# A change to a kernel

A Trainium2 kernel in raw Bass. Each change is traced through the code before it is run; then its result is given, and at the end why.

## The inputs

From the reference program:

~~~python
kernel_name = 'mk_adaln_d1_jaxref_r4_4f21b8'
~~~

The reference program's inputs, by name, type and shape:

~~~text
L0_attn_x: float32 [4, 1024, 256]
L0_attn_ln_gamma: float32 [256]
L0_attn_ln_beta: float32 [256]
L0_attn_q_gamma: float32 [64]
L0_attn_k_gamma: float32 [64]
L0_attn_w_q: float32 [256, 256]
L0_attn_w_k: float32 [256, 256]
L0_attn_w_v: float32 [256, 256]
L0_attn_w_o: float32 [256, 256]
L0_attn_b_o: float32 [256]
L0_ffn_wqkv: float32 [2, 256, 1536]
L0_ffn_q_scale: float32 [2, 64]
L0_ffn_k_scale: float32 [2, 64]
L0_ffn_wo: float32 [2, 512, 256]
L0_ffn_ln_g: float32 [2, 256]
L0_ffn_ln_b: float32 [2, 256]
L0_ffn_w1: float32 [2, 256, 1364]
L0_ffn_b1: float32 [2, 1364]
L0_ffn_w2: float32 [2, 682, 256]
L0_ffn_b2: float32 [2, 256]
L0_c: float32 [4, 256]
L0_wmod: float32 [256, 1536]
~~~

## The kernel

This version passes the check below. Parts that the changes do not touch are left out, as marked.

~~~python
from contextlib import ExitStack
import numpy as np
import concourse.bass as bass
from concourse import mybir
F32 = mybir.dt.float32
F32R = mybir.dt.float32r
U32 = mybir.dt.uint32
I32 = mybir.dt.int32
ALU = mybir.AluOpType
ACT = mybir.ActivationFunctionType
AX = mybir.AxisListType.X
P = 128
B, N, D = 4, 1024, 256
NT = N // P
KC = D // P
GH, HD = 4, 64
# ... lines 17 to 21 left out
LH = 8
INNER = LH * HD
PAIRS = LH // 2
HID = D * 4 * 2 // 3
NL = 2
NC = -(-HID // P)
CS = [HID // NC + (j < HID % NC) for j in range(NC)]
CO = [sum(CS[:j]) for j in range(NC)]
# ... lines 30 to 33 left out
QUAD = 4
GROUPS = NL * B * NT // QUAD
GL = GROUPS // NL
UNITS = GROUPS * QUAD
UL = UNITS // NL
ROUNDS = QUAD * PAIRS
HC = 2 * NC
# ... lines 41 to 44 left out
    def __init__(self, eng, sem, per_turn=0):
        self.eng, self.sem, self.per_turn, self.turn, self.n = eng, sem, per_turn, 0, 0
# ... lines 47 to 62 left out
def setup_block(nc, io, scratch, w, cols):
    with ExitStack() as ctx:
# ... lines 65 to 82 left out
        loaded = sem("loaded")
# ... lines 84 to 100 left out
        def _(sp):
            with nc.allow_non_contiguous_dma(reason="1024 words of c, transposed"):
                for k in range(KC):
                    sp.dma_start(c_t[:, k, :], io["c"].rearrange("b (k p) -> k p b", k=KC)[k]).then_inc(loaded, 16)
            sp.dma_start(wmod[:, :, :], io["wmod"].rearrange("(k p) n -> p k n", k=KC)).then_inc(loaded, 16)
            for i, name in enumerate(("wq", "wk", "wv", "wo")):
                sp.dma_start(raw[:, i, :, :], io[name].rearrange("(o p) n -> p o n", o=KC)).then_inc(loaded_w, 16)
            sp.dma_start(w["ident"][:, :], io["ident"]).then_inc(loaded_w, 16)
            for i, name in enumerate(("q_gamma", "k_gamma")):
                with nc.allow_non_contiguous_dma(reason="feature columns of the gains of q and k"):
                    for e in range(2):
                        sp.dma_start(w["g"][HD * e:HD * e + HD, i:i + 1], io[name].rearrange("(p a) -> p a", a=1)).then_inc(loaded_w, 16)
            sp.dma_start(w["bo"][:, :], io["bo"].unsqueeze(0).to_broadcast([P, D])).then_inc(loaded_w, 16)
            with nc.allow_non_contiguous_dma(reason="feature columns of the layer norm's gain and bias"):
                for i, name in enumerate(("ln_gamma", "ln_beta")):
                    sp.dma_start(w["ln"][:, i, :], io[name].rearrange("(k p) -> p k", k=KC)).then_inc(loaded_w, 16)
            sp.wait_ge(const_set, 2)
            for i, name in enumerate(("lg", "lb")):
                sp.dma_start(par[4 * i:4 * i + 4, :], io[name].rearrange("l (k p) -> (l k) p", k=KC)).then_inc(loaded_p, 16)
            for i in range(4):
                r, row = 8 + NC * i, io["b1"].rearrange("l (g n) -> (l g) n", g=2)[i]
                sp.dma_start(par[r:r + NF, 0:CS[0]], row[0:CO[NF]].rearrange("(c p) -> c p", c=NF)).then_inc(loaded_p, 16)
                sp.dma_start(par[r + NF:r + NC, 0:CS[-1]], row[CO[NF]:HID].rearrange("(c p) -> c p", c=NC - NF)).then_inc(loaded_p, 16)
            for l in range(2):
                sp.dma_start(raw1[:, l, :, :], io["w1"][l].rearrange("(k p) n -> p k n", k=KC)).then_inc(loaded_1, 16)
# ... lines 126 to 133 left out
        def _(act):
            act.wait_ge(loaded, 48)
            act.activation(c_exp[:, :, :], c_t[:, :, :], ACT.Exp, scale=-1.0).then_inc(exp_done, 1)
# ... lines 137 to 169 left out
        def _(dve):
# ... lines 171 to 173 left out
            dve.wait_ge(loaded, 48)
# ... lines 175 to 219 left out
        self.eng, self.level = eng, {}
    def wait_ge(self, sem, n):
        if self.level.get(id(sem), 0) < n:
            self.level[id(sem)] = n
            self.eng.wait_ge(sem, n)
# ... lines 225 to 248 left out
def attention_block(nc, io, scratch, w):
    with ExitStack() as ctx:
# ... lines 251 to 402 left out
        def _(eng):
# ... lines 404 to 453 left out
            def project(kind, i, ps):
                if kind == "xt":
                    n, k = divmod(i, KC)
                    t.wait_ge(xn_ready, 4 * n + 4)
                    for a in range(4):
                        last = eng.transpose(ps[:, P * a:P * a + P], x[:, n % 3, a, P * k:P * k + P], ident[:, :])
                elif kind == "qk":
                    n, a = divmod(i, 4)
                    t.wait_ge(xlo_ready, 2 * n + 2)
                    c = slice(P * a, P * a + P)
                    last = split3(eng, ps, [(x_hi[:, k, c], x_lo[:, k, c]) for k in range(KC)],
                                  [(hi[:, k, 0:A_QW], lo[:, k, 0:A_QW]) for k in range(KC)])
                elif kind == "v":
                    for e in range(2):
                        c = slice(P * (2 * (i % 2) + e), P * (2 * (i % 2) + e) + P)
                        last = split3(eng, ps[:, D * e:D * e + D], [(x_hi[:, k, c], x_lo[:, k, c]) for k in range(KC)],
                                      [(hi[:, k, A_QW:A_QW + D], lo[:, k, A_QW:A_QW + D]) for k in range(KC)])
                elif kind == "qt":
                    h, m = divmod(i, 4)
                    t.wait_ge(qn_ready, 4 * h + 4)
                    c = (D if m % 2 == 0 else 0) + P * (m // 2)
                    for a in range(4):
                        last = eng.transpose(ps[:, P * a:P * a + P], qk[:, (4 * h + a) % 8, c:c + P], ident[:, :])
                elif kind == "mx":
                    t.wait_ge(mxp_ready, i + 1)
                    last = eng.transpose(ps[:, 0:P], mxp[:, i % 2, :], ident[:, :])
                else:
                    b, a = i // 4, i % 4 // 2
                    t.wait_ge(y_ready, 4 * b + 3 + a)
                    for e in range(2):
                        c = slice(P * (2 * (i % 2) + e), P * (2 * (i % 2) + e) + P)
                        last = split3(eng, ps[:, D * e:D * e + D], [(y_hi[:, 2 * p + a, c], y_lo[:, 2 * p + a, c]) for p in range(2)],
                                      [(hi[:, p, 3 * D:4 * D], lo[:, p, 3 * D:4 * D]) for p in range(2)])
                last.then_inc(done[kind], 1)
# ... lines 488 to 505 left out
        def _(eng):
# ... lines 507 to 519 left out
            def evict(kind, i):
# ... lines 521 to 523 left out
                if kind == "xt":
# ... lines 525 to 527 left out
                    eng.activation(x_hi[:, k, :], ps, ACT.Identity, scale=ln[:, 0, k:k + 1], bias=ln[:, 1, k:k + 1]).then_inc(xhi_ready, 1)
# ... lines 529 to 541 left out
                elif kind == "v":
                    n, a = divmod(i, 2)
                    if n >= A_VR:
                        b, e = divmod(n - A_VR, 2)
                        t.wait_ge(pv_done, NT * (4 * b + 3) + 4 * e + 4)
                    eng.copy(v[:, n % A_VR, 2 * a:2 * a + 2, :], ps.rearrange("p (a d) -> p a d", a=2)).then_inc(v_ready, 1)
                else:
# ... lines 549 to 552 left out
                    else:
                        eng.activation(qt_place(i)[0], ps, ACT.Identity, scale=g[:, 2:3]).then_inc(th_ready, 1)
            def apply(c, col, what, ready):
                t.wait_ge(chain_ready, chains(c))
                eng.activation(what, what, ACT.Identity, scale=cr[:, c % 2, col:col + 1], bias=nmr[:, c % 2, col:col + 1]).then_inc(ready, 1)
            for n, j, R in ticks():
# ... lines 559 to 563 left out
                if at == NT - 1 and 0 <= U < A_UNITS:
                    t.wait_ge(pv_done, NT * (U + 1))
# ... lines 566 to 588 left out
        def _(eng):
# ... lines 590 to 596 left out
            eng.tensor_copy(one_r[:, :].rearrange("p (a d) -> p a d", a=2), one[:, :].unsqueeze(1).to_broadcast([P, 2, HD])).then_inc(preset, 1)
# ... lines 598 to 633 left out
            def evict(kind, i):
# ... lines 635 to 652 left out
                elif kind == "mx":
                    if i >= 2:
                        t.wait_ge(done["s"], NT * (i - 1))
                    eng.tensor_tensor(mrow[:, i % 2, :].rearrange("p (t n) -> p t n", t=4), ps[:, 0:P].unsqueeze(1).to_broadcast([P, 4, P]),
                                      blk[:, :, :], ALU.mult).then_inc(m_ready, 1)
                else:
# ... lines 659 to 661 left out
                    eng.tensor_tensor(ps, ps, ga[:, b % 2, :].unsqueeze(1).to_broadcast([P, 2, D]), ALU.mult).then_inc(t_ready, 1)
# ... lines 663 to 686 left out
            for n, j, R in ticks():
# ... lines 688 to 701 left out
                if j in (6, 7, 8, 9) and 0 <= n < A_HALVES:
# ... lines 703 to 705 left out
                    eng.tensor_reduce(ss[:, j - 6, :], scr[:, u % 2, :].rearrange("p (g d) -> p g d", d=HD), AX, ALU.add).then_inc(scr_used, 1)
# ... lines 707 to 721 left out
                if n == A_HALVES + 5 and j in (3, 7):
# ... lines 723 to 728 left out
                    eng.tensor_tensor(what, what, m3[:, 0, :].unsqueeze(1).to_broadcast([P, 2, D]), ALU.add).then_inc(h0v_ready, 1)
# ... lines 730 to 732 left out
        def _(eng):
# ... lines 734 to 736 left out
            for n, j, R in ticks():
# ... lines 738 to 774 left out
                if odd == 0 and 0 <= b < B and j in (2, 3, 5, 7):
                    i = 4 * b + (2, 3, 5, 7).index(j)
                    if not h0_last(i):
# ... lines 778 to 782 left out
                        eng.tensor_tensor(what, what, m3[:, 0, :].unsqueeze(1).to_broadcast([P, 2, D]), ALU.add).then_inc(h0_ready, 1)
        @block.sync
        def _(eng):
# ... lines 786 to 788 left out
            def load_x(h):
                if h >= 3:
                    t.wait_ge(done["xt"], 2 * (h - 3) + 2)
                eng.dma_start(x[:, h % 3, :, :], tokens(io["x"], h // 2, A_QW * (h % 2), 4)).then_inc(x_loaded[h % 3], 16)
            def load_rows(what, b, first, count, loaded):
                eng.dma_start(what, scratch["mod"][b:b + 1, D * first:D * (first + count)].to_broadcast([P, D * count])).then_inc(loaded, 16)
# ... lines 795 to 799 left out
            for n, j, R in ticks():
# ... lines 801 to 812 left out
                if odd == 0 and 0 <= b < B:
# ... lines 814 to 817 left out
                    if j in (2, 3, 11, 14):
# ... lines 819 to 823 left out
                        eng.dma_start(xr[:, i % 2, :, :], tokens(io["x"], b, 2 * P * (i % 4), 2)).then_inc(xr_loaded[i % 2], 16)
                if b == B - 1 and odd == 0 and j == 4:
                    t.wait_ge(done["xt"], 2 * (2 * B - 3) + 2)
                    for i in range(4 * B - 2, 4 * B):
                        eng.dma_start(xr_at(i), tokens(io["x"], b, 2 * P * (i % 4), 2)).then_inc(xe_loaded, 16)
# ... lines 829 to 851 left out
        before = self.holder.get(bank)
# ... lines 853 to 862 left out
def layers_block(nc, io, scratch, out, ident, cols):
    with ExitStack() as ctx:
# ... lines 865 to 871 left out
        w2 = [sb(f"w2_{s}", [P, NC, D], F32R) for s in ("hi", "lo")]
        scales = sb("scales", [P, 4, HD])
        tab = sb("tab", [P, NT, 4, HD])
# ... lines 875 to 881 left out
        t1 = sb("t1", [P, 2, 2 * LH, HD])
# ... lines 883 to 924 left out
        tab_ready = sem("tab_ready")
        wq_loaded, wo_loaded, w1_loaded, w2_loaded = (sem(f"{n}_loaded") for n in ("wq", "wo", "w1", "w2"))
        wq_hi, wo_hi, w1_hi, w2_hi = (sem(f"{n}_split") for n in ("wq", "wo", "w1", "w2"))
        wq_ready, wo_ready, w1_ready, w2_ready = (sem(f"{n}_ready") for n in ("wq", "wo", "w1", "w2"))
        piece_loaded = sem("piece_loaded")
# ... lines 930 to 990 left out
        AT_2 = [pt[:, i, :, :].rearrange("p c n -> p (c n)") for i in range(2)] + pieces[3:4]
# ... lines 992 to 994 left out
        def _(eng):
# ... lines 996 to 1002 left out
            def qkv(n, a):
# ... lines 1004 to 1006 left out
                w.wait_ge(wq_ready, KC if n < UL else KC + 2 * 3)
# ... lines 1008 to 1010 left out
            def qk_transpose(n):
                rows = t1[:, n % 2, :, :].rearrange("p h d -> p (h d)")
                for kind, c in (("q_t", 0), ("k_t", INNER)):
                    ps = fill(w, kind, n, "T")
                    w.wait_ge(rot_ready, n + 1)
                    for j in range(PAIRS):
                        last = eng.transpose(ps[:, P * j:P * j + P], rows[:, c + P * j:c + P * j + P], ident[:, :])
                    last.then_inc(done[kind][0], 1)
            def scores(n, c):
# ... lines 1020 to 1023 left out
                for e in range(2):
                    rows = slice(HD * e, HD * e + HD)
# ... lines 1026 to 1037 left out
            def values(n, c):
# ... lines 1039 to 1043 left out
                for e in range(2):
                    q = HD * (2 * c + e)
                    for v, s in enumerate(slots_of(n)):
                        last = eng.matmul(banks["O"][HD * e:HD * e + HD, P * c:P * c + P], vt[:, s, q:q + HD], pt[:, R % 2, 2 * e + v, :],
                                          start=(v == 0), stop=(v == windows(n) - 1))
                last.then_inc(pv_done, 1)
            def project(n):
                ps = fill(w, "wo", n, "T")
                w.wait_ge(o_ready, n + 1)
                w.wait_ge(wo_ready, 1 if n < UL else 3)
                split3(eng, ps[:, 0:D], [(o_hi[:, n % 2, c, :], o_lo[:, n % 2, c, :]) for c in range(PAIRS)],
                       [(wo[0][:, c, :], wo[1][:, c, :]) for c in range(PAIRS)]).then_inc(done["wo"][0], 1)
# ... lines 1056 to 1061 left out
            def hidden(m):
                q, j = divmod(m, NC)
                for kind, a, e in (("g", HID, 0), ("a", 0, 1)):
                    ps = fill(w, kind, m, f"A{2 * (m % 2) + e}")
                    w.wait_ge(f_ready, 2 * q + 2)
                    w.wait_ge(w1_ready, KC if m < HC * GL else KC + 6)
                    c = slice(CO[j] + a, CO[j] + a + CS[j])
                    split3(eng, ps[0:CS[j], 0:2 * P], [(w1[0][:, k, c], w1[1][:, k, c]) for k in range(KC)],
                           [(f_hi[:, q % 2, k, :], f_lo[:, q % 2, k, :]) for k in range(KC)]).then_inc(done[kind][0], 1)
            def outputs(m):
                q, j = divmod(m, NC)
# ... lines 1073 to 1079 stand in the diff
                    c = slice(P * i, P * i + P)
                    eng.matmul(ps, u_hi[0:n, s, c], w2[0][0:n, j, :], start=(j == 0 and i == 0), stop=False, skip_group_check=True)
                    eng.matmul(ps, u_hi[0:n, s, c], w2[1][0:n, j, :], start=False, stop=False, skip_group_check=True)
                    last = eng.matmul(ps, u_lo[0:n, s, c], w2[0][0:n, j, :], start=False, stop=(j == NC - 1), skip_group_check=True)
                last.then_inc(w2_done, 1)
            h_transpose(0), h_transpose(1)
            for g in range(-1, GROUPS + 1):
                first, following, m0 = QUAD * g, QUAD * (g + 1), HC * g
                if g == GROUPS:
                    for j in range(NC):
                        outputs(HC * (g - 1) + NC + j)
                    break
                if g >= 0:
                    for r in range(0, EARLY, 2):
                        if r >= 4:
                            p_transpose(*head(first, r - 4)), p_transpose(*head(first, r - 3))
                        scores(*head(first, r)), scores(*head(first, r + 1))
# ... lines 1097 to 1106 stand in the diff
                            values(*head(first, r - 4)), values(*head(first, r - 3))
                for k in range(SLOTS):
                    ahead = following < UNITS
                    r = EARLY + 2 * k
                    if g >= 0 and k < 4:
                        p_transpose(*head(first, r - 4)), p_transpose(*head(first, r - 3))
                    if g >= 0 and k < 2:
                        scores(*head(first, r)), scores(*head(first, r + 1))
# ... lines 1115 to 1122 stand in the diff
                            h_transpose(following + 1)
                        if k < 4:
                            values(*head(first, r - 4)), values(*head(first, r - 3))
                    if k in (4, 7) and ahead:
                        h_transpose(following + 1 + k // 3)
# ... lines 1128 to 1131 left out
                    if k in (10, 11) and ahead:
                        qk_transpose(following + k - 10)
# ... lines 1134 to 1136 left out
        def _(eng):
# ... lines 1138 to 1166 left out
            def exps(n, c):
# ... lines 1168 to 1170 left out
                for e in range(2):
                    w.wait_ge(sm_ready, 2 * R + e + 1)
                    row = sm[:, R % SS, e, 0:P * windows(n)]
                    eng.activation(row, row, ACT.Exp, bias=nb[:, R % SS, e:e + 1], scale=-1.0,
                                   accum_out=rsum[:, R % SS, e:e + 1]).then_inc(ex_ready, 1)
            def pt_out(n, c):
# ... lines 1177 to 1179 left out
                if n >= QUAD * (GL + 1):
                    w.wait_ge(w2_ready, 2 + 3)
# ... lines 1182 to 1196 left out
            def gelu(m):
# ... lines 1198 to 1201 left out
                if m >= HC * (GL - 1):
                    w.wait_ge(wq_ready, KC + 6)
                if m >= HC * GL:
                    w.wait_ge(w1_ready, KC + 6)
                c = 8 + 2 * NC * (m // (HC * GL)) + NC + j
                eng.activation(ge[0:CS[j], m % 2, :], ps[0:CS[j], 0:2 * P], ACT.Gelu, bias=cols[0:CS[j], c:c + 1]).then_inc(ge_ready, 1)
            def u_split(m):
# ... lines 1209 to 1212 left out
                eng.copy(u_hi[0:CS[j], m % US, :], up[0:CS[j], m % 3, :]).then_inc(uhi_ready, 1)
# ... lines 1214 to 1217 left out
            def first_w2_wo():
                w.wait_ge(w2_loaded, 32)
                eng.copy(w2[0][0:CS[0], 0:NF, :], raw_2[0:CS[0], 0:NF, :]).then_inc(w2_hi, 1)
                eng.copy(w2[0][0:CS[-1], NF:NC, :], raw_2[0:CS[-1], NF:NC, :]).then_inc(w2_hi, 1)
                w.wait_ge(wo_loaded, 16)
                eng.copy(wo[0][:, :, :].rearrange("p c n -> p (c n)"), raw_o).then_inc(wo_hi, 1)
            def first_w1():
                w.wait_ge(w1_loaded, 32)
                for k in range(KC):
                    eng.activation(w1[0][:, k, :], raw_1[k][:, 0:2 * HID], ACT.Copy, scale=cols[:, k:k + 1]).then_inc(w1_hi, 1)
            def piece_q(i):
                w.wait_ge(piece_loaded, 16 * (4 if i < 4 else 6))
# ... lines 1230 to 1232 left out
            def piece_o(i):
                w.wait_ge(piece_loaded, 16 * 10)
                filled(w, "wo", UL - 1)
                eng.copy(wo[0][:, 2 * i:2 * i + 2, :].rearrange("p c n -> p (c n)"), AT_O[i]).then_inc(wo_hi, 1)
            def piece_1(i):
                w.wait_ge(piece_loaded, 16 * (10 if i < 2 else 14))
                filled(w, "a", HC * GL - 1)
                k, s = divmod(i, 3)
# ... lines 1241 to 1247 stand in the diff
            first_wqkv()
            h_out(0), h_out(1)
            for g in range(-1, GROUPS):
                first, following, m0 = QUAD * g, QUAD * (g + 1), HC * g
                ahead = following < UNITS
                if g >= 0:
                    for r in range(EARLY):
# ... lines 1255 to 1261 left out
                        if r == 10 and ahead:
                            h_out(following)
                        if g == GL - 1:
                            for i in W_Q.get(r, ()):
                                piece_q(i)
                        if g == GL:
# ... lines 1268 to 1271 left out
                for k in range(SLOTS):
# ... lines 1273 to 1278 left out
                    if k < HC and ahead:
                        qkv_out(following + k // 3, k % 3)
# ... lines 1281 to 1288 stand in the diff
                        h_out(following + 1 + k // 3)
                    if k in (2, 5, 10, 12) and ahead:
                        squares(following + k // 3 - k // 10)
# ... lines 1292 to 1297 left out
                    if k in (11, 12) and ahead:
                        qk_out(following + k - 11)
# ... lines 1300 to 1303 left out
                if g >= 0:
                    u_split(m0 + HC - 1)
        @block.vector
        def _(eng):
# ... lines 1308 to 1317 left out
            def norms(q, also=None):
                w.wait_ge(sq_used, 2 * q + 2)
                n = 4 * LH
                link.done(eng.tensor_scalar(ss[:, q % 2, 0:n], ss[:, q % 2, 0:n], NORM_EPS ** 2, None, ALU.max))
                if also is not None:
                    j = 2 * (also % 2)
                    link.done(eng.tensor_scalar(ss[:, q % 2, n:n + 2], mv[:, j:j + 2, 1], LN_EPS, None, ALU.add))
# ... lines 1325 to 1334 stand in the diff
            def minima(n, c):
                R = PAIRS * n + c
                filled(w, "s", R)
                w.wait_ge(par_loaded, 16 * 3)
                w.wait_ge(w2_ready, 2)
# ... lines 1340 to 1357 left out
            def residual(n):
                ps = filled(w, "wo", n)
                x = xs[:, n % XS, 0:3:2, :]
                eng.tensor_tensor(x, ps[:, 0:D].rearrange("p (c n) -> p c n", c=2), x, ALU.add).then_inc(x1_ready, 1)
# ... lines 1362 to 1366 left out
            def deviation(q):
                j = 2 * (q % 2)
                link(eng.tensor_scalar(var[:, :], mv[:, j:j + 2, 1], LN_EPS, None, ALU.add))
# ... lines 1370 to 1376 stand in the diff
                    if n >= 2:
                        filled(w, "x_t", n - 2)
                    eng.tensor_scalar(xn[:, n % 2, :].rearrange("p (c n) -> p c n", c=2), xs[:, n % XS, 0:2, :],
                                      mv[:, n % QUAD, 0:1], scale[:, n % 2:n % 2 + 1], ALU.subtract, ALU.mult).then_inc(xn_ready, 1)
# ... lines 1381 to 1385 left out
            def up_out(m):
# ... lines 1387 to 1389 left out
                if m >= HC * (GL - 1):
                    w.wait_ge(wq_ready, KC + 6)
                if m >= HC * GL:
# ... lines 1393 to 1395 left out
                c = 8 + 2 * NC * (m // (HC * GL)) + j
                eng.scalar_tensor_tensor(out=up[0:CS[j], m % 3, :], in0=ps[0:CS[j], 0:2 * P], scalar=cols[0:CS[j], c:c + 1],
                                         in1=ge[0:CS[j], m % 2, :], op0=ALU.add, op1=ALU.mult).then_inc(up_ready, 1)
            def u_split(m):
                j = m % NC
                w.wait_ge(uhi_ready, m + 1)
                eng.tensor_tensor(u_lo[0:CS[j], m % US, :], up[0:CS[j], m % 3, :], u_hi[0:CS[j], m % US, :].bitcast(F32),
                                  ALU.subtract).then_inc(u_ready, 1)
            def y_out(q):
                ps = filled(w, "y", q)
                w.wait_ge(xb_ready, 2 * q + 2)
                y = yb[:, 2 * (q % 2):2 * (q % 2) + 2, :].rearrange("p a d -> p (a d)")
                eng.tensor_tensor(y, ps[:, :], y, ALU.add).then_inc(y_ready, 1)
            def first_wqkv():
                for k in range(KC):
                    w.wait_ge(wq_hi, k + 1)
                    eng.tensor_tensor(wqkv[1][:, k, :], raw_q[:, k, :], wqkv[0][:, k, :].bitcast(F32), ALU.subtract).then_inc(wq_ready, 1)
# ... lines 1413 to 1425 left out
            for g in range(-1, GROUPS + 1):
                first, following, m0 = QUAD * g, QUAD * (g + 1), HC * g
                ahead = following < UNITS
                if g == GROUPS:
                    u_split(m0 - 1)
                    y_out(2 * g - 2), y_out(2 * g - 1)
                    break
                if g >= 0:
# ... lines 1434 to 1441 stand in the diff
                        if r == 0 and g >= 1:
# ... lines 1443 to 1452 stand in the diff
                            h_split(following)
                        if g == GL:
                            for i in W_1.get(r - 1, ()):
                                piece_1(i)
                for k in range(SLOTS):
                    r = EARLY + 2 * k
                    if k in (5, 8) and ahead:
                        h_split(following + 2 + (k - 5) // 3)
                    if g >= 0:
# ... lines 1462 to 1467 left out
                        if k == 0:
                            residual(first + 1)
                            if ahead:
                                h_split(following + 1)
# ... lines 1472 to 1479 left out
                        if k == 4:
                            residual(first + 2)
                    if k >= 5 and g >= 0:
                        up_out(m0 + k - 5)
                    if k >= 6 and g >= 0:
# ... lines 1485 to 1493 stand in the diff
                                deviation(first // 2 + 1)
                                layer_norm(first // 2 + 1, rs)
                    if k == 7 and ahead:
                        norms(following // 2, also=first // 2 + 1 if g >= 0 else None)
                        if g >= 0:
                            layer_norm(first // 2 + 1, rn[:, (following // 2) % 2, 4 * LH:4 * LH + 2])
                    if k == 9 and g >= 0:
                        f_split(first + 2), f_split(first + 3)
# ... lines 1502 to 1508 stand in the diff
                    up_out(m0 + HC - 1)
                    u_split(m0 + HC - 2)
# ... lines 1511 to 1520 stand in the diff
                H2 = HD // 2
# ... lines 1522 to 1528 stand in the diff
                    eng.tensor_tensor(dst[:, :, :, lo:lo + H2], src[:, :, :, hi:hi + H2],
                                      table[:, :, 1, lo:lo + H2].unsqueeze(2).to_broadcast([P, 2, LH, H2]),
# ... lines 1531 to 1533 left out
                eng.tensor_tensor(t1[:, n % 2].rearrange("p (a h) d -> p a h d", a=2), src,
                                  table[:, :, 0, :].unsqueeze(2).to_broadcast([P, 2, LH, HD]), ALU.mult).then_inc(trig_ready, 1)
            def probabilities(n, c):
# ... lines 1537 to 1539 left out
                eng.tensor_tensor(row, row, rinv[:, R % SS, :].unsqueeze(2).to_broadcast([P, 2, P * windows(n)]), ALU.mult).then_inc(pn_ready, 1)
# ... lines 1541 to 1546 left out
            def finish(n):
# ... lines 1548 to 1551 left out
                w.wait_ge(gate_loaded, 16 * (i // NT + 1))
# ... lines 1553 to 1556 left out
            def first_w2_wo():
                w.wait_ge(w2_hi, 2)
                eng.tensor_tensor(w2[1][0:CS[0], 0:NF, :], raw_2[0:CS[0], 0:NF, :], w2[0][0:CS[0], 0:NF, :].bitcast(F32),
                                  ALU.subtract).then_inc(w2_ready, 1)
                eng.tensor_tensor(w2[1][0:CS[-1], NF:NC, :], raw_2[0:CS[-1], NF:NC, :], w2[0][0:CS[-1], NF:NC, :].bitcast(F32),
                                  ALU.subtract).then_inc(w2_ready, 1)
# ... lines 1563 to 1565 left out
            def piece_q(i):
# ... lines 1567 to 1569 left out
                eng.tensor_tensor(wqkv[1][:, k, c], AT_Q[i], wqkv[0][:, k, c].bitcast(F32), ALU.subtract).then_inc(wq_ready, 1)
# ... lines 1571 to 1573 left out
                                  wo[0][:, 2 * i:2 * i + 2, :].rearrange("p c n -> p (c n)").bitcast(F32), ALU.subtract).then_inc(wo_ready, 1)
            def piece_2(i):
                w.wait_ge(w2_hi, 2 + i + 1)
# ... lines 1577 to 1583 stand in the diff
                if g == GROUPS:
                    for n in range(first - QUAD, first):
                        finish(n)
                    break
                if g >= 0:
                    for r in range(EARLY):
                        if r >= 2 and r % 2 == 0:
                            probabilities(*head(first, r - 2)), probabilities(*head(first, r - 1))
                        if r in (2, 6) and g >= 1:
# ... lines 1593 to 1598 stand in the diff
                        if g == GL:
                            for i in W_O.get(r, ()):
                                piece_o(i)
                for k in range(SLOTS):
# ... lines 1603 to 1614 stand in the diff
                        first_w2_wo()
        @block.sync
        def _(eng):
            w = Once(eng)
            def load(n):
# ... lines 1620 to 1629 left out
                src = scratch["x"][l, b]
                eng.dma_start(xs[:, s, 0:3:2, :], src[t * P + 1:t * P + P + 1, :].rearrange("p (c n) -> p c n", c=2)).then_inc(xs_loaded[s], 16)
                eng.dma_start(xs[:, s, 1, :], src[t * P:t * P + P, P:D]).then_inc(xs_loaded[s], 16)
# ... lines 1633 to 1643 left out
            def load_base(n):
# ... lines 1645 to 1650 left out
                else:
                    w.wait_ge(w2_ready, 2 + 3)
                if t == 0:
                    if b:
                        w.wait_ge(gy_ready, i)
                    eng.dma_start(gate[:, :], scratch["gate"][b:b + 1, :].to_broadcast([P, D])).then_inc(gate_loaded, 16)
                eng.dma_start(base[:, n % 2, :], scratch["base"][b, t * P:t * P + P, :]).then_inc(base_loaded[n % 2], 16)
            def store(n):
                l, b, t = place(n)
                if l == 0:
                    w.wait_ge(y_ready, n // 2 + 1)
                    dst = scratch["x"][1, b, t * P + 1:t * P + P + 1, :]
                else:
# ... lines 1664 to 1678 stand in the diff
                for i in range(6):
                    if i == 4:
                        w.wait_ge(wq_ready, KC + 2)
                    k, s = divmod(i, 3)
                    take(AT_Q[i], io["wqkv"][1, P * k:P * k + P, 512 * s:512 * s + 512])
            def take_1(i):
                k, s = divmod(i, 3)
                take(AT_1[i][:, 0:W1C[s].stop - W1C[s].start], io["w1"][1, P * k:P * k + P, W1C[s]])
            def take_rest():
                w.wait_ge(u_ready, HC * GL)
                filled(w, "x_t", UL - 1)
                w.wait_ge(wq_ready, KC + 6)
                for i in range(2):
                    take(AT_O[i].rearrange("p (c n) -> p c n", c=2), io["f_wo"][1, 2 * P * i:2 * P * i + 2 * P, :].rearrange("(c p) n -> p c n", c=2))
                take_1(0), take_1(1)
                w.wait_ge(wo_ready, 3)
# ... lines 1695 to 1711 stand in the diff
            eng.dma_start(raw_o.rearrange("p (c n) -> p c n", c=PAIRS), io["f_wo"][0].rearrange("(c p) n -> p c n", c=PAIRS)).then_inc(wo_loaded, 16)
            for k in range(KC):
                eng.dma_start(raw_1[k][:, 0:2 * HID], io["w1"][0, P * k:P * k + P, :]).then_inc(w1_loaded, 16)
            eng.dma_start(mask[:, :, :], io["mask"]).then_inc(par_loaded, 16)
            for l in range(NL):
                eng.dma_start(b2[:, l, :], io["b2"][l:l + 1, :].to_broadcast([P, D])).then_inc(par_loaded, 16)
            for g in range(GROUPS):
                first, following = QUAD * g, QUAD * (g + 1)
                ahead = following < UNITS
                def quarter(i):
                    if ahead:
                        load(following + i)
                if g == 0:
                    top(0)
                quarter(0)
# ... lines 1727 to 1746 stand in the diff
            store(UNITS - 2), store(UNITS - 1)
            for j in range(QUAD):
                w.wait_ge(y_stored[j], 16 * GROUPS)
def constants():
    f32 = np.float32
    half = np.arange(0, HD, 2, dtype=f32)
    pos = np.arange(N, dtype=f32)
    freqs = pos[:, None] * (f32(1.0) / f32(10000.0) ** (half / f32(HD)))
    xbase = (half + f32(0.4 * HD)) / f32(1.4 * HD)
    scale = xbase[None, :] ** ((pos[:, None] - N // 2) / f32(P // 2))
    cos, sin = np.cos(freqs), np.sin(freqs)
    tabs = [np.concatenate(t, axis=-1) for f in (scale, 1.0 / scale)
            for t in ((cos * f, cos * f), (-sin * f, sin * f))]
    tabs[0], tabs[1] = -QK_SCALE * tabs[0], -QK_SCALE * tabs[1]
    rope = np.stack(tabs, axis=1).reshape(NT, P, 4, HD)
    q, k = np.arange(P)[:, None], np.arange(P)[None, :]
    own = np.where(k <= q, 0.0, BIG)
    before = np.where(k >= q, 0.0, BIG)
# ... lines 1765 to 1767 left out
def build(nc, io, out, kind="Internal"):
    def dram(name, shape):
        return nc.dram_tensor(name, shape, F32, kind=kind).ap() if kind != "Internal" else nc.dram_tensor(name, shape, F32).ap()
# ... lines 1771 to 1776 left out
    with ExitStack() as ctx:
# ... lines 1778 to 1781 left out
        with ExitStack() as inner:
# ... lines 1783 to 1786 left out
            setup_block(nc, io, scratch, w, cols)
            attention_block(nc, io, scratch, w)
        layers_block(nc, io, scratch, out, ident, cols)
_INS = {"x": "L0_attn_x", "ln_gamma": "L0_attn_ln_gamma", "ln_beta": "L0_attn_ln_beta", "q_gamma": "L0_attn_q_gamma",
# ... lines 1791 to 1793 left out
        "w1": "L0_ffn_w1", "b1": "L0_ffn_b1", "w2": "L0_ffn_w2", "b2": "L0_ffn_b2", "c": "L0_c", "wmod": "L0_wmod"}
def kernel(**inputs):
# ... lines 1796 to 1800 left out
    io = {k[3:]: nc.dram_tensor(k, a.shape, mybir.dt.from_np(a.dtype), kind="ExternalInput").ap() for k, a in arrays.items()}
# ... lines 1802 to 1805 left out
~~~

## The check

Each version is built for the chip and then run in the instruction-level simulator with its race detector on. The run must end, and the outputs must be finite and agree with the reference within bounds. A version can fail by a data race, a semaphore race, a deadlock, NaN or inf, wrong values, a read of memory that it has not written, or a refusal by the build. The simulator fills memory that was never written with NaN and refuses most reads of bytes that still belong to an earlier tile.

## Change 1, to the kernel above

~~~diff
--- before.py
+++ after.py
@@ -1073,7 +1073,7 @@
                 if j == 0:
                     fill(w, "y", q, "OP"[q % 2])
                 w.wait_ge(u_ready, m + 1)
-                w.wait_ge(w2_ready, 2 if m < HC * GL else 2 + 3)
+                w.wait_ge(w2_ready, 2 if m < HC * GL else 2 + min(j // 2 + 1 + 3 * (q - 2 * GL), 3))
                 n, s = CS[j], m % US
                 for i in range(2):
                     ps = banks["OP"[q % 2]][:, D * i:D * i + D]
@@ -1097,10 +1097,10 @@
                         if g >= 1:
                             for j in OUT_AT.get(r, ()):
                                 outputs(HC * (g - 1) + NC + j)
+                        if r in (6, 8):
+                            qk_transpose(first + 2 + (r - 6) // 2)
                         if r == 8:
                             project(first)
-                        if r in (6, 8):
-                            qk_transpose(first + 2 + (r - 6) // 2)
                         if r == 10 and following < UNITS:
                             h_transpose(following)
                         if r >= 4:
@@ -1115,8 +1115,8 @@
                     if k < HC and ahead:
                         qkv(following + k // 3, k % 3)
                     if g >= 0:
-                        if k in (0, 4, 6):
-                            project(first + (1, 0, 2, 3)[k // 2])
+                        if k in (0, 4, 5):
+                            project(first + max(1, k - 2))
                         if k == 3:
                             x_transpose(first), x_transpose(first + 1)
                         if k == 0 and ahead:
@@ -1241,7 +1241,8 @@
                 n = W1C[s].stop - W1C[s].start
                 eng.activation(w1[0][:, k, W1C[s]], AT_1[i][:, 0:n], ACT.Copy, scale=cols[:, 2 + k:3 + k]).then_inc(w1_hi, 1)
             def piece_2(i):
-                w.wait_ge(piece_loaded, 16 * 17)
+                w.wait_ge(piece_loaded, 16 * 15)
+                w.wait_ge(w2_loaded, 32 + (32 if i else 0))
                 filled(w, "y", 2 * GL - 1)
                 n = CS[2 * i]
                 eng.copy(w2[0][0:n, 2 * i:2 * i + 2, :].rearrange("p c n -> p (c n)"), AT_2[i][0:n, :]).then_inc(w2_hi, 1)
@@ -1281,8 +1282,8 @@
                     if g >= 0:
                         if k < 2:
                             exps(*head(first, r)), exps(*head(first, r + 1))
-                        if g == GL and k in (6, 7, 8):
-                            piece_2(k - 6)
+                        if g == GL and k in (7, 9, 11):
+                            piece_2((k - 7) // 2)
                         if k == 3:
                             f_out(first), f_out(first + 1)
                     if (k in (4, 7) or k == 0 and g >= 0) and ahead:
@@ -1325,10 +1326,12 @@
                     n += 2
                 link.wait()
                 rsqrt(eng, link, rn[:, q % 2, 0:n], ss[:, q % 2, 0:n], ra[:, 0:n])
-            def rotated(n):
+            def added(n):
                 w.wait_ge(trig_ready, 3 * n + 3)
                 a = t1[:, n % 2]
                 eng.tensor_tensor(a, a, t2[:, n % 2], ALU.add).then_inc(t2_used, 1)
+            def rotated(n):
+                a = t1[:, n % 2]
                 w.wait_ge(t2_used, n + 1)
                 eng.tensor_tensor(a, a, rn[:, (n // 2) % 2, 2 * LH * (n % 2):2 * LH * (n % 2) + 2 * LH].unsqueeze(2).to_broadcast([P, 2 * LH, HD]),
                                   ALU.mult).then_inc(rot_ready, 1)
@@ -1370,7 +1373,7 @@
                 rsqrt(eng, link, rs[:, :], var[:, :], tmp[:, :])
             def layer_norm(q, scale):
                 if q >= (UL - QUAD) // 2:
-                    w.wait_ge(wq_ready, KC + 6)
+                    w.wait_ge(wq_ready, KC + 3)
                 if q >= UL // 2:
                     w.wait_ge(w1_ready, KC + 6)
                 for n in (2 * q, 2 * q + 1):
@@ -1434,8 +1437,6 @@
                     for r in range(EARLY):
                         if r == 8:
                             o_split(first)
-                        if r == 4 and g >= 1:
-                            y_out(2 * g - 1)
                         if r >= 2 and r % 2 == 0:
                             inverse(*head(first, r - 2)), inverse(*head(first, r - 1))
                         minima(*head(first, r))
@@ -1443,10 +1444,12 @@
                             u_split(m0 - 1)
                         if r == 1 and g >= 1:
                             y_out(2 * g - 2)
-                        if r == 3:
-                            norms(first // 2 + 1)
-                        if r in (5, 7):
-                            rotated(first + 2 + (r - 5) // 2)
+                        if r in (3, 6):
+                            added(first + 1 + r // 3)
+                        if r in (4, 7):
+                            rotated(first + 1 + r // 3)
+                        if r == 5 and g >= 1:
+                            y_out(2 * g - 1)
                         if r == 9:
                             residual(first)
                         if r == 11 and ahead:
@@ -1485,9 +1488,9 @@
                         u_split(m0 + k - 6)
                     if g >= 0:
                         if k == 5:
+                            residual(first + 3)
+                        if k == 6:
                             moments(first + 2)
-                        if k == 6:
-                            residual(first + 3)
                         if k == 7:
                             moments(first + 3)
                             if not ahead:
@@ -1502,7 +1505,10 @@
                     if k in (3, 6, 11, 13) and ahead:
                         sums(following + k // 3 - 1)
                     if k in (8, 9) and ahead:
+                        added(following + k - 8)
                         rotated(following + k - 8)
+                    if k == 14 and ahead:
+                        norms(following // 2 + 1)
                     if g == -1 and k == 7:
                         first_w1()
                 if g >= 0:
@@ -1511,10 +1517,10 @@
         @block.gpsimd
         def _(eng):
             w = Once(eng)
-            def tables(l):
+            def tables(l, i):
+                part = tab[:, NT // 4 * i:NT // 4 * i + NT // 4, :, :].rearrange("p t c d -> p t (c d)")
                 w.wait_ge(tab_loaded, 16 * 7 * (l + 1))
-                eng.tensor_tensor(tab[:, :, :, :].rearrange("p t c d -> p t (c d)"), tab[:, :, :, :].rearrange("p t c d -> p t (c d)"),
-                                  scales[:, :, :].rearrange("p c d -> p (c d)").unsqueeze(1).to_broadcast([P, NT, 4 * HD]),
+                eng.tensor_tensor(part, part, scales[:, :, :].rearrange("p c d -> p (c d)").unsqueeze(1).to_broadcast([P, NT // 4, 4 * HD]),
                                   ALU.mult).then_inc(tab_ready, 1)
             def trig(n):
                 l, b, t = place(n)
@@ -1522,7 +1528,7 @@
                 src = qk[:, n % 3].rearrange("p (a h) d -> p a h d", a=2)
                 dst = t2[:, n % 2].rearrange("p (a h) d -> p a h d", a=2)
                 table = tab[:, t].rearrange("p (a s) d -> p a s d", a=2)
-                w.wait_ge(tab_ready, l + 1)
+                w.wait_ge(tab_ready, 4 * (l + 1))
                 w.wait_ge(qk_ready, 2 * n + 2)
                 w.wait_ge(sq_used, n + 1)
                 for lo, hi in ((0, H2), (H2, 0)):
@@ -1577,7 +1583,8 @@
                 n = CS[2 * i]
                 eng.tensor_tensor(w2[1][0:n, 2 * i:2 * i + 2, :].rearrange("p c n -> p (c n)"), AT_2[i][0:n, :],
                                   w2[0][0:n, 2 * i:2 * i + 2, :].rearrange("p c n -> p (c n)").bitcast(F32), ALU.subtract).then_inc(w2_ready, 1)
-            tables(0)
+            for i in range(4):
+                tables(0, i)
             for g in range(-1, GROUPS + 1):
                 first, following, m0 = QUAD * g, QUAD * (g + 1), HC * g
                 ahead = following < UNITS
@@ -1593,6 +1600,8 @@
                             finish(first - 4 + r // 3), finish(first - 3 + r // 3)
                         if r == 10:
                             x_bias(first)
+                        if g == GL - 1 and r in (8, 9, 10, 11):
+                            tables(1, r - 8)
                         if g == GL - 1:
                             for i in W_Q.get(r, ()):
                                 piece_q(i)
@@ -1603,12 +1612,10 @@
                     r = EARLY + 2 * k
                     if k < 3 and g >= 0:
                         probabilities(*head(first, r - 2)), probabilities(*head(first, r - 1))
-                    if g == GL and k in (6, 7, 8):
-                        piece_2(k - 6)
+                    if g == GL and k in (7, 9, 11):
+                        piece_2((k - 7) // 2)
                     if k in (1, 5, 7) and g >= 0:
                         x_bias(first + 1 + (k - 1) // 3)
-                    if g == GL - 1 and k == 3:
-                        tables(1)
                     if k in (4, 7, 12, 14) and ahead:
                         trig(following + {4: 0, 7: 1, 12: 2, 14: 3}[k])
                     if g == -1 and k == 5:
@@ -1664,15 +1671,16 @@
                     w.wait_ge(y2_ready, n - UL + 1)
                     dst = out[b, t * P:t * P + P, :]
                 eng.dma_start(dst, yb[:, n % QUAD, :]).then_inc(y_stored[n % QUAD], 16)
-            def tables(l):
+            def table(l):
                 eng.dma_start(tab[:, :, :, :].rearrange("p t c d -> p t (c d)"), io["rope"].rearrange("t p c d -> p t (c d)")).then_inc(tab_loaded, 16)
+            def scale(l):
                 for i, name in enumerate(("q_scale", "k_scale")):
                     row = io[name][l:l + 1, :]
                     eng.dma_start(scales[:, 2 * i, :], row.to_broadcast([P, HD])).then_inc(tab_loaded, 16)
                     eng.dma_start(scales[:, 2 * i + 1, 0:HD // 2], row[:, HD // 2:HD].to_broadcast([P, HD // 2])).then_inc(tab_loaded, 16)
                     eng.dma_start(scales[:, 2 * i + 1, HD // 2:HD], row[:, 0:HD // 2].to_broadcast([P, HD // 2])).then_inc(tab_loaded, 16)
-            def take(dst, src):
-                eng.dma_start(dst, src).then_inc(piece_loaded, 16)
+            def take(dst, src, loaded=piece_loaded):
+                eng.dma_start(dst, src).then_inc(loaded, 16)
             def take_q():
                 w.wait_ge(u_ready, HC * (GL - 1))
                 filled(w, "x_t", UL - QUAD - 1)
@@ -1695,17 +1703,16 @@
                 w.wait_ge(w1_ready, KC + 2)
                 for i in range(2, 6):
                     take_1(i)
-            def take_2():
+            def take_2(i):
                 w.wait_ge(w1_ready, KC + 6)
                 w.wait_ge(pv_done, PAIRS * QUAD * (GL + 1))
-                for i in range(3):
-                    n = CS[2 * i]
-                    take(AT_2[i][0:n, :].rearrange("p (c n) -> p c n", c=2),
-                         io["w2"][1, CO[2 * i]:CO[2 * i] + 2 * n, :].rearrange("(c p) n -> p c n", c=2))
+                n = CS[2 * i]
+                take(AT_2[i][0:n, :].rearrange("p (c n) -> p c n", c=2),
+                     io["w2"][1, CO[2 * i]:CO[2 * i] + 2 * n, :].rearrange("(c p) n -> p c n", c=2), w2_loaded if i else piece_loaded)
             load(0), load(1)
             eng.dma_start(raw_q, io["wqkv"][0].rearrange("(k p) n -> p k n", k=KC)).then_inc(wq_loaded, 16)
             load(2), load(3)
-            tables(0)
+            table(0), scale(0)
             w2_v = io["w2"]
             eng.dma_start(raw_2[0:CS[0], 0:NF, :], w2_v[0, 0:CO[NF], :].rearrange("(c p) n -> p c n", c=NF)).then_inc(w2_loaded, 16)
             eng.dma_start(raw_2[0:CS[-1], NF:NC, :], w2_v[0, CO[NF]:HID, :].rearrange("(c p) n -> p c n", c=NC - NF)).then_inc(w2_loaded, 16)
@@ -1727,20 +1734,25 @@
                 if g == GL - 1:
                     take_q()
                     w.wait_ge(trig_ready, 3 * UL)
-                    tables(1)
+                    table(1)
                 if g == GL:
                     take_rest()
+                if g == 1:
+                    w.wait_ge(tab_ready, 4)
+                    scale(1)
                 if g >= 1:
                     store(first - 2), store(first - 1)
                 shift(first)
                 quarter(1)
                 shift(first + 1)
                 quarter(2)
-                if g == GL:
-                    take_2()
                 shift(first + 2)
                 quarter(3)
+                if g == GL:
+                    take_2(0)
                 shift(first + 3)
+                if g == GL:
+                    take_2(1), take_2(2)
                 load_base(first), load_base(first + 1)
                 store(first), store(first + 1)
                 load_base(first + 2), load_base(first + 3)
~~~

### Trace

1. Hunks in order.
   - PE `outputs`: the `w2_ready` threshold becomes staged.
   - PE r=8: `qk_transpose(first+3)` now precedes `project(first)` (bank T).
   - PE slots: `project` moves to k = 0, 4, 5.
   - ACT `piece_2`: waits change to `piece_loaded` 15·16 plus `w2_loaded`. ACT and Pool call it at k = 7, 9, 11.
   - DVE: `rotated` is split into `added` and `rotated` (t1, t2, rn).
   - DVE `layer_norm`: waits `wq_ready` KC+3 instead of KC+6.
   - DVE EARLY: `y_out(2g-1)` moves from the head of r=4 to after the minima of r=5. `norms(first//2+1)` leaves r=3; `added` runs at r=3, 6 and `rotated` at r=4, 7.
   - DVE slots: `residual(first+3)` moves to k=5 and `moments(first+2)` to k=6. The odd-pair norms move to k=14.
   - Pool: `tables` becomes four parts (`tab`, `tab_ready` 4 per layer), and layer 1 moves to g=GL-1, r=8..11.
   - SP: the `tables` DMAs split into `table` and `scale`, and `take_2` splits by piece.

2. Constants. UNITS=64, GROUPS=16, GL=8, UL=32, KC=2, PAIRS=4, ROUNDS=16. HID=682, NC=6, HC=12, and CS is four of 114 then two of 113. The calls `scores(*head(first, r))` with r=EARLY+2k, k<2, finish rounds up to 15, so EARLY=12.

3. Does the staged `w2_ready` cover each chunk? For q=16, j=0,1 wait for 3, j=2,3 for 4 and j=4,5 for 5. Piece i fills chunks 2i and 2i+1 and raises the count to 3+i. For q=17 the term is at least 4, capped to 3, so the wait is 5. Every chunk is covered.

4. Do the w2 load counts match? `take_q` gives 6 increments, AT_O two, and w1 six, a total of 14. `take_2(0)` makes it 15. Pieces 1 and 2 add 32 to the earlier 32 in `w2_loaded`, and ACT waits for the full 64 before either, so no partial DMA count is consumed. `load_base(first)` still follows `take_2(2)` on SP.

5. Tables. Layer 0 raises `tab_loaded` by 7·16=112. At g=1 SP waits `tab_ready` 4 before `scale(1)`, so all four reads of `scales` are finished. Six DMAs reach 208 and `table(1)` reaches 224, the value Pool waits for. `table(1)` follows `trig_ready` 96, so no layer 0 trig still reads `tab`. The layer 1 trig waits for 8, which equals four parts twice.

6. Could Pool's `tables(1, 0)` at r=8 block `take_q`? SP needs `wq_ready` KC+2 before it reaches `table(1)`, so Pool must run pieces 0 and 1 before r=8. `W_Q` is left out, as is the address of `xn` among the pieces, which decides the KC+3 wait. Neither carries the verdict.

7. `added` / `rotated`. At r=3, 1+3//3=2; at r=6 it is 3; r=4 and 7 give 2 and 3. `norms(following//2+1)` runs at k=14 after `sums(following+3)` at k=13, so its `sq_used` need of following+4 follows the squares and sums. The Trainium skill's vector engine page says the DRAIN does not make a same-engine read-after-write safe. Here `rotated` waits `t2_used` n+1, raised by an `added` issued after the norms on the in-order Vector queue, so t1 has a wait and rn is behind it.

8. `project(first+3)` at k=5: the printed T user before it is `h_transpose(following+2)` at k=4. DVE `h_split(following+2)` stands at the head of k=5, ahead of `residual(first+3)`. At r=8, scores 8 and 9 are issued before the swapped T work, so `minima(9)` can run without `project(first)`. No cycle is printed there.

9. The moved `y_out`. `fill(w, "y", q, "OP"[q % 2])` puts y(2g-1), an odd q, in bank P. For g=1 this is y(1). PE starts its outputs in group 0's tail through `OUT_AT`, and the bank is free only when DVE has run `y_out(1)`.

10. Who takes P next? Banks named in print are T, O, P and A0 to A3, and the scores need their own. A score round holds 2 heads × 2 windows × 128 columns = 512 fp32, one full 2 KiB bank, which makes eight. `values` uses `banks["O"]`. The probability transposes also need 4×128=512 columns; the body of `p_transpose` is left out, but P is the bank this budget leaves to them. The old head-of-round position of `y_out(2g-1)` at r=4, before `minima(4)`, fits exactly that hand-over.

11. Run PE at g=1, r=4:
    - `p_transpose(*head(first, 0)), p_transpose(*head(first, 1))`
    - then `scores(*head(first, 4)), scores(*head(first, 5))`

    The first transpose's fill of P must wait for the eviction of y(1). Scores 4 and 5 sit behind it in the PE stream.

12. Run DVE at g=1. At r=3 it issues `minima(3)` and `added(6)`. At r=4 it issues the inverses for rounds 2 and 3, then `minima(*head(first, 4))`, whose `filled(w, "s", R)` waits for scores 4. `y_out(1)` now comes only at r=5, after `minima(5)`. Before the change it was issued at r=4 ahead of `minima(4)`, needing only scores up to round 3.

13. The cycle: PE transpose 0 waits for `y_out(1)`; `y_out(1)` is queued behind `minima(4)`; `minima(4)` waits for scores 4; scores 4 is queued behind transpose 0. No other engine evicts y in the printed lines. Group 0 escapes, because both placements have `g >= 1`.

14. Weighing. The counts of w2, the tables and the rotations close. The `W_Q` order and the KC+3 alias stay unseen, and both concern g=7. The bank P cycle arises on every schedule at g=1 and would be met first, resting on the inference that the probability transposes use P. The forecast is a deadlock between PE and DVE in group 1; a pass remains possible if that transpose uses another bank.

Verdict before the run: it deadlocks (chance of passing: 27 in 100).

### Result

The version passed the check. It also gave the right result on a Trainium2 chip.

## Why change 1 passed

A near version failed with a semaphore race:

~~~text
SemaphoreRace: Activation (I-19425) waits for semaphore $207 l_piece_loaded >= 240, which can be met by SP (I-28723) (incremented it to 240) and also by SP (I-28729) (incremented it to 272): on hardware the wait may pass after either.
~~~

From that version to this one:

~~~diff
--- before.py
+++ after.py
@@ -1242,5 +1242,6 @@
                 eng.activation(w1[0][:, k, W1C[s]], AT_1[i][:, 0:n], ACT.Copy, scale=cols[:, 2 + k:3 + k]).then_inc(w1_hi, 1)
             def piece_2(i):
-                w.wait_ge(piece_loaded, 16 * (15 if i == 0 else 17))
+                w.wait_ge(piece_loaded, 16 * 15)
+                w.wait_ge(w2_loaded, 32 + (32 if i else 0))
                 filled(w, "y", 2 * GL - 1)
                 n = CS[2 * i]
@@ -1679,6 +1680,6 @@
                     eng.dma_start(scales[:, 2 * i + 1, 0:HD // 2], row[:, HD // 2:HD].to_broadcast([P, HD // 2])).then_inc(tab_loaded, 16)
                     eng.dma_start(scales[:, 2 * i + 1, HD // 2:HD], row[:, 0:HD // 2].to_broadcast([P, HD // 2])).then_inc(tab_loaded, 16)
-            def take(dst, src):
-                eng.dma_start(dst, src).then_inc(piece_loaded, 16)
+            def take(dst, src, loaded=piece_loaded):
+                eng.dma_start(dst, src).then_inc(loaded, 16)
             def take_q():
                 w.wait_ge(u_ready, HC * (GL - 1))
@@ -1708,5 +1709,5 @@
                 n = CS[2 * i]
                 take(AT_2[i][0:n, :].rearrange("p (c n) -> p c n", c=2),
-                     io["w2"][1, CO[2 * i]:CO[2 * i] + 2 * n, :].rearrange("(c p) n -> p c n", c=2))
+                     io["w2"][1, CO[2 * i]:CO[2 * i] + 2 * n, :].rearrange("(c p) n -> p c n", c=2), w2_loaded if i else piece_loaded)
             load(0), load(1)
             eng.dma_start(raw_q, io["wqkv"][0].rearrange("(k p) n -> p k n", k=KC)).then_inc(wq_loaded, 16)
~~~

The change is most exposed where `take_2` is split. SP issues `take_2(0)`, later `take_2(1), take_2(2)`, and no printed wait on ACT's `piece_2(0)` stands between them.

The near version put all three DMAs on `piece_loaded`, taking it to 240, 256 and 272, while ACT waited for `16 * (15 if i == 0 else 17)`. Its message says that the 240 wait can be met by I-28723 (240) and also by I-28729 (272).

The Trainium skill's DMA page gives the chip's rule: engines finish independently, so a later DMA's increments can fill a shared count before the earlier data lands.

Here `w2_loaded if i else piece_loaded` makes piece 0 the last increment of `piece_loaded`: 6 + 2 + 6 + 1 = 15 DMAs, or 240. Pieces 1 and 2 take `w2_loaded` from 32 to 64, its final total, and ACT waits for all 64 before using either.

The `w2_loaded` wait of 32 for piece 0 repeats the one in `first_w2_wo`. The printed `wait_ge` emits nothing for a level already reached, if ACT's left-out `w` is that helper. Even a new wait at 32 would not race: SP issues the later increments behind `w.wait_ge(pv_done, PAIRS * QUAD * (GL + 1))`, whose chain runs through `minima` and its `w.wait_ge(w2_ready, 2)`, so they are ordered after the two increments that make up the 32. The simulator and chip runs show this version sound; the near version was not run on a chip as far as shown.

The trace in hindsight. Step 10 went wrong. It gave bank P to `p_transpose` by a count of eight banks, assuming that scores and transposes cannot share A0 to A3. `hidden` fills those banks, but the last scores are issued at `k < 2` and `up_out` starts at `k >= 5`, so sharing over time was open and the count proved nothing.

Step 9 names bank P for y(1) rightly but misplaces its outputs. `outputs(HC * (g - 1) + NC + j)` under `if g >= 1` runs q = 2g-1 in the early rounds of group g itself, not in the tail of group g-1. P is therefore holding that sum during these rounds. The printed hand-over is for O: `y_out(2 * g - 2)` at r=1 frees it before `values`, which starts at r=4. The cycle in steps 11 to 13 has no printed edge from P to the transpose, and the passing run refutes it.

Step 4 counted the totals rightly but asked only about partial counts. It never asked whether a later DMA could meet the wait for 240, nor about the wait for 32.

To carry over. When a batch of DMAs is split so that its first part is waited for alone, check that every later DMA that increments the semaphore of that wait is ordered after the wait or after the increments that the wait counts. A deadlock edge through a PSUM bank needs a printed `fill` or operand that names the bank, not a count of the banks left over.
